# A change to a kernel

A Trainium2 kernel in raw Bass. Each change is traced through the code before it is run; then its result is given, and at the end why.

## The inputs

From the reference program:

~~~python
kernel_name = 'mk_dlrm_tower_d1_rec_r8_a25f33'
~~~

The reference program's inputs, by name, type and shape:

~~~text
dense_ctx: float32 [512, 16]
ids: int32 [512, 32]
tbl_0: float32 [125000, 64]
tbl_1: float32 [125000, 64]
tbl_2: float32 [125000, 64]
tbl_3: float32 [1250, 64]
tbl_4: float32 [1000, 64]
tbl_5: float32 [12500, 64]
tbl_6: float32 [12500, 64]
tbl_7: float32 [12500, 64]
tbl_8: float32 [1250, 64]
tbl_9: float32 [1250, 64]
tbl_10: float32 [1000, 64]
tbl_11: float32 [1250, 64]
tbl_12: float32 [1250, 64]
tbl_13: float32 [1000, 64]
tbl_14: float32 [1250, 64]
tbl_15: float32 [1250, 64]
tbl_16: float32 [1000, 64]
tbl_17: float32 [1250, 64]
tbl_18: float32 [1250, 64]
tbl_19: float32 [1000, 64]
tbl_20: float32 [1250, 64]
tbl_21: float32 [1250, 64]
tbl_22: float32 [1250, 64]
tbl_23: float32 [1250, 64]
tbl_24: float32 [1250, 64]
tbl_25: float32 [12500, 64]
tbl_26: float32 [1250, 64]
tbl_27: float32 [12500, 64]
tbl_28: float32 [12500, 64]
tbl_29: float32 [1250, 64]
tbl_30: float32 [12500, 64]
tbl_31: float32 [1250, 64]
W_top1: float32 [272, 512]
b_top1: float32 [512]
W_top2: float32 [512, 256]
b_top2: float32 [256]
W_top3: float32 [256, 1]
L0_rec_W0: float32 [128, 1024]
L0_rec_b0: float32 [128]
L0_rec_W1: float32 [128, 4096]
L0_rec_b1: float32 [128]
~~~

## The kernel

This version passes the check below. Lines that stand in the diff are not repeated here, as marked.

~~~python
import concourse.bass as bass
from concourse import mybir
from contextlib import ExitStack
import numpy as np
B = 512
M = 32
D = 64
O = 128
HALF = M // 2
SHIFTS = 4
LAST = 4
PAIRS = SHIFTS * HALF + LAST
GRAM = HALF // 2
COLS = PAIRS + GRAM + 1
VCOLS = PAIRS + 1
UNIT = 32
SUB = UNIT // 2
GROUP = 8
UNITS = 4
CHUNK = UNIT * UNITS
CHUNKS = B // CHUNK
# ... lines 22 to 32 stand in the diff
    with ExitStack() as ctx:
        def sb(name, cols, dt=F32):
            return ctx.enter_context(nc.sbuf_tensor(name, [128, cols], dt))
        def sem(name):
            return ctx.enter_context(nc.semaphore(name))
        def at(t, col, dims, part=0, parts=128):
            row = t[:, :].ap[0][0]
            return bass.AP(t[:, :].tensor, part * row + col, [[row, parts]] + dims)
        t_sb = sb("t_sb", 2 * COLS * CHUNK)
        coef = sb("coef", VCOLS * O)
        coef_t_at = COLS * CHUNK
        rows = sb("rows", UNITS * TILES * D)
        prod = [sb(f"prod{n}", SUB // 2 * 4 * COLS) for n in range(4)]
        xx = [sb(f"xx{n}", SUB * 2 * M) for n in range(2)]
        w1_sb = sb("w1_sb", M * O)
        w0p_sb = sb("w0p_sb", 4 * VCOLS)
# ... lines 49 to 55 stand in the diff
        y_sb = sb("y_sb", B)
        cin_bias = sb("cin_bias", 4)
        top_bias = sb("top_bias", 6)
        top3_sb = sb("top3_sb", 2)
        idx = sb("idx", ALL * TILES, I32)
        cross = coef
        pair_in, cross_in, base_in = 0, 2 * 4 * VCOLS, 2 * 4 * VCOLS + 4 * HALF * HALF
        ids_in = base_in + idx.shape[1]
        top1_at, top1d_at = 0, 2 * TOP1
        top2_at = top1d_at + TOP1
        dense_at = top2_at + 4 * TOP2
        z_at = dense_at + B
# ... lines 68 to 80 stand in the diff
        small_in_sb = sem("small_in_sb")
        top_in_sb = sem("top_in_sb")
# ... lines 83 to 89 stand in the diff
        prod_ready = sem("prod_ready")
        fills_ready = sem("fills_ready")
        w0_ready = sem("w0_ready")
# ... lines 93 to 102 stand in the diff
        coef_tr = sem("coef_tr")
        coef_ready = [sem(f"coef_ready{n}") for n in range(2)]
        l1_done, l1_ready = sem("l1_done"), sem("l1_ready")
# ... lines 106 to 116 stand in the diff
            if n > 0:
                eng.wait_ge(s, n)
        block = ctx.enter_context(nc.Block())
        @block.sync
        def _(sp):
            sp.dma_start(at(t_sb, ids_in, [[1, idx.shape[1]]]).bitcast(I32), ids).then_inc(ids_in_sb, 16)
            sp.dma_start(at(t_sb, pair_in, [[1, 2 * 4 * VCOLS]]), w0p).then_inc(w0p_in_sb, 16)
            for n, (x0, x1) in enumerate(zip(W1_PARTS, W1_PARTS[1:])):
                sp.dma_start(w1_sb[:, x0 * O:x1 * O], w1t[:, x0 * O:x1 * O]).then_inc(w1_in_sb[n], 16)
            sp.dma_start(at(t_sb, cross_in, [[1, 4 * HALF * HALF]]), w0x).then_inc(w0x_in_sb, 16)
            sp.dma_start(cin_bias[:, 0:2], cin_b).then_inc(small_in_sb, 16)
            sp.dma_start(top_bias[:, :], b_top).then_inc(small_in_sb, 16)
            sp.wait_ge(u_done, 2 * M)
            sp.dma_start(w0g_sb[:, :], w0g).then_inc(w0g_in_sb, 16)
# ... lines 131 to 138 stand in the diff
        def t_at(u):
            return u // UNITS % 2 * COLS * CHUNK + u % UNITS * UNIT
        def copier(group, p):
# ... lines 142 to 154 stand in the diff
            g = v // 2
            p, x0 = prod[2 * (u % 2) + g], g * SUB // 2 * 2 * M + HALF
            for n in range(GROUP // 2):
                j = GROUP // 2 * (v % 2) + n
                x = x0 + j * 2 * M
                for k in range(2):
                    for e in range(2):
                        y = (4 * j + 2 * k + e) * COLS
                        for r in range(2):
                            last = pe.matmul(bank(TG + 2 * (v % 2) + r, n * COLS, COLS, 32 * (2 * e + k), M),
                                             xx[u % 2][D * r:D * (r + 1), x:x + M],
                                             p[D * r:D * (r + 1), y:y + COLS], start=True, stop=True)
            return last
        def wide_group(pe, u, v):
            g = v // 2
            p, x0 = prod[2 * (u % 2) + g], g * SUB // 2 * 2 * M + HALF
            for n in range(2):
                for i in range(2):
                    j = 4 * (v % 2) + 2 * i + n
                    x, y = x0 + j * 2 * M, 4 * j * COLS
                    for k in range(2):
                        for r in range(2):
                            last = pe.matmul(bank(TG + 2 * (v % 2) + r, 2 * n * COLS, 2 * COLS, 32 * (2 * i + k), M),
                                             xx[u % 2][D * r:D * (r + 1), x:x + M],
                                             p[D * r:D * (r + 1), y + 2 * k * COLS:y + 2 * (k + 1) * COLS],
                                             start=True, stop=True)
            return last
        def t_group(pe, u, v):
            if v % 2 == 0:
                pe.wait_ge(gram_ready, 2 * u + v // 2 + 1)
                pe.wait_ge(prod_ready, 2 * u + v // 2 + 1)
            for n in range(2):
                wait(pe, t_copied[n], copied(n, 4 * u + v - 1))
            last = (narrow_group if u < UNITS else wide_group)(pe, u, v)
            last.then_inc(t_done, 1)
        def copy_t(eng, copy, n, u, v):
# ... lines 191 to 197 stand in the diff
                dst = at(t_sb, t_at(u) + v * GROUP // 2, [[CHUNK, COLS], [SUB, 2], [1, GROUP // 2]])
                copy(dst, src).then_inc(t_copied[n], 1)
            for p in range(2 if u >= UNITS else 0):
                if copier(4 * u + v, p) != n:
                    continue
                for e in range(2):
                    src = at(psum, (TG + 2 * (v % 2)) * BANK + e * COLS, [[1, COLS], [BANK, 2], [2 * COLS, 2]], D * p, D)
                    dst = at(t_sb, t_at(u) + v * GROUP + 4 * p, [[CHUNK, COLS], [2, 2], [1, 2]], D * e, D)
                    last = copy(dst, src)
                last.then_inc(t_copied[n], 1)
        def act_copy_t(act, u, v):
            copy_t(act, lambda o, i: act.activation(o, i, ACT.Copy), 0, u, v)
# ... lines 210 to 236 stand in the diff
            if n >= len(W_BANKS):
                by = W_BY[n - len(W_BANKS)]
                pe.wait_ge(u_copied[by], W_BY[:n - len(W_BANKS) + 1].count(by))
        def pair_product(pe, x):
            if x in W1_PARTS:
                pe.wait_ge(w1_in_sb[W1_PARTS.index(x)], 16)
            if x == 0:
                pe.wait_ge(w0_ready, 1)
            w_bank_free(pe, x)
            pe.matmul(bank(W_BANKS[x % len(W_BANKS)], 0, 4 * VCOLS), w1_sb[:, x * O:(x + 1) * O], w0p_sb[:, :],
                      start=True, stop=True).then_inc(u_done, 1)
        def cross_product(pe, x):
            if x == 0:
                pe.wait_ge(w0_ready, 2)
            w_bank_free(pe, M + x)
            k, y = divmod(x, HALF)
            c = (2 * k * HALF + y) * HALF
            pe.matmul(bank(W_BANKS[(M + x) % len(W_BANKS)], 0, HALF * HALF), w1_sb[:, x * O:(x + 1) * O],
                      w0x_sb[:, c:c + HALF * HALF], start=True, stop=True).then_inc(u_done, 1)
        def copy_pairs(eng, copy, x):
            eng.wait_ge(u_done, x + 1)
            src = at(psum, W_BANKS[x % len(W_BANKS)] * BANK, [[VCOLS, 4], [1, VCOLS]])
            copy(at(t_sb, coef_t_at + x, [[M, 4], [128, VCOLS]]), src).then_inc(u_copied[PAIR_BY[x]], 1)
        def copy_cross(eng, copy, x):
            eng.wait_ge(u_done, M + x + 1)
            copy(cross[:, x * HALF * HALF:(x + 1) * HALF * HALF],
                 bank(W_BANKS[(M + x) % len(W_BANKS)], 0, HALF * HALF)).then_inc(u_copied[CROSS_BY[x]], 1)
        XS, KS = HALF * HALF, HALF ** 3
        def add_cross(dve, e, i, k, dims, src, src_dims):
            dst = coef_t_at + i * 128 + 2 * M * e + HALF + HALF * k
            return dve.tensor_tensor(at(t_sb, dst, dims), at(t_sb, dst, dims),
                                     at(cross, k * KS + src, src_dims), ALU.add)
        def fold_first(dve, k):
            for e in range(2):
                add_cross(dve, e, 0, k, [[HALF * 128, SHIFTS], [128, HALF], [1, HALF]],
                          SHIFTS * e * HALF, [[HALF, SHIFTS], [XS, HALF], [1, HALF]])
                last = add_cross(dve, e, SHIFTS * HALF, k, [[128, LAST], [1, HALF]],
                                 LAST * e * XS + HALF // 2 * HALF, [[XS, LAST], [1, HALF]])
            last.then_inc(fold_step, 1)
        def fold_second(dve, k, shifts):
            for s in shifts:
                e, i = divmod(s, SHIFTS)
                for h, n in ((0, HALF - s), (HALF - s, s)) if s else ():
                    last = add_cross(dve, e, i * HALF + h, k, [[128, n], [1, HALF]],
                                     (h + s) % HALF * XS + (HALF - s) * HALF, [[XS, n], [1, HALF]])
            for e in range(2 if 0 in shifts else 0):
                last = add_cross(dve, e, SHIFTS * HALF, k, [[128, LAST], [1, HALF]],
                                 (HALF // 2 + LAST * e) * XS + HALF // 2 * HALF, [[XS, LAST], [1, HALF]])
            last.then_inc(fold_step, 1)
        def transpose_coef(pe, n):
            if n < HALF and n % 4 == 0:
                pe.wait_ge(fold_step, FOLDED + 1 + n // 4)
            if n >= 4:
                pe.wait_ge(coef_ready[COPIER[n - 4]], COPIER[:n - 3].count(COPIER[n - 4]))
            for i in range(4 * n, min(4 * n + 4, VCOLS)):
                c = coef_t_at + i * 128
                last = pe.matmul(bank(C_BANKS[n % 4], (i - 4 * n) * 128, 128), t_sb[:, c:c + 128],
                                 ident[:, :], is_transpose=True, start=True, stop=True)
            last.then_inc(coef_tr, 1)
        def copy_coef(eng, copy, n):
            eng.wait_ge(fold_step, 2 if n < HALF // 2 else FOLDED + SHIFTS)
# ... lines 298 to 342 stand in the diff
            return L2_LAST[j] if c == END else bank(TOP, j * CHUNK, CHUNK)
        def l3_out(c):
            return L3_LAST if c == END else bank(TOP, 2 * CHUNK, CHUNK, 0, 1)
# ... lines 346 to 359 stand in the diff
                for n in range(2):
                    w, z = top1_at + n * TOP1 + 128 * j, z_at + n * B + c * CHUNK
                    last = pe.matmul(l1_out(c, j), w1_sb[:, w:w + 128], w1_sb[:, z:z + CHUNK], start=False, stop=(n == 1))
                if c == END or j == TOP1 // 128 - 1:
                    last.then_inc(l1_done, 1)
        def l1_relu(act, c):
            for j in range(TOP1 // 128):
                act.wait_ge(l1_done, c + 1 + (j if c == END else 0))
                act.activation(hid1[c % 2][:, j * CHUNK:(j + 1) * CHUNK], l1_out(c, j), ACT.Relu,
                               bias=top_bias[:, j:j + 1]).then_inc(l1_ready, 1)
        def l2(pe, c):
            for j in range(TOP2 // 128):
                for n in range(TOP1 // 128):
                    if j == 0 and (c == END or n == 0):
                        pe.wait_ge(l1_ready, TOP1 // 128 * c + (n + 1 if c == END else TOP1 // 128))
                    w = top2_at + n * TOP2 + 128 * j
                    last = pe.matmul(l2_out(c, j), w1_sb[:, w:w + 128], hid1[c % 2][:, n * CHUNK:(n + 1) * CHUNK],
                                     start=(n == 0), stop=(n == 3))
                if c == END or j == TOP2 // 128 - 1:
                    last.then_inc(l2_done, 1)
        def l2_relu(act, c):
            for j in range(TOP2 // 128):
                act.wait_ge(l2_done, c + 1 + (j if c == END else 0))
                act.activation(hid2[c % 2][:, j * CHUNK:(j + 1) * CHUNK], l2_out(c, j), ACT.Relu,
                               bias=top_bias[:, 4 + j:5 + j]).then_inc(l2_ready, 1)
        def l3(pe, c):
            for n in range(TOP2 // 128):
                if c == END or n == 0:
                    pe.wait_ge(l2_ready, TOP2 // 128 * c + (n + 1 if c == END else TOP2 // 128))
                last = pe.matmul(l3_out(c), top3_sb[:, n:n + 1], hid2[c % 2][:, n * CHUNK:(n + 1) * CHUNK],
                                 start=(n == 0), stop=(n == 1))
            last.then_inc(l3_done, 1)
        def copy_y(act, c):
# ... lines 393 to 400 stand in the diff
            pool.wait_ge(ident_zero, 1)
            pool.affine_select(out=ident[:, :], in_=ident[:, :], compare_op=ALU.not_equal, fill=1.0, base=0,
                               pattern=[[-1, 128]], channel_multiplier=1).then_inc(ident_ready, 1)
# ... lines 404 to 417 stand in the diff
            for n in range(10):
# ... lines 419 to 467 stand in the diff
            l2(pe, END)
            l3(pe, END)
        @block.scalar
        def _(act):
            def plain(o, i):
# ... lines 473 to 531 stand in the diff
            l2_relu(act, END)
            copy_y(act, END)
        @block.vector
        def _(dve):
            dve.wait_ge(ids_in_sb, 32)
            n = idx.shape[1]
            dve.tensor_tensor(idx[:, :], at(t_sb, ids_in, [[1, n]]).bitcast(I32),
                              at(t_sb, base_in, [[1, n]]).bitcast(I32), ALU.add).then_inc(idx_ready, 1)
            dve.wait_ge(w0p_in_sb, 16)
            n = 4 * VCOLS
            dve.tensor_tensor(w0p_sb[:, :], t_sb[:, pair_in:pair_in + n], t_sb[:, pair_in + n:pair_in + 2 * n],
                              ALU.add).then_inc(w0_ready, 1)
            for n in range(8):
                last = dve.memset(at(prod[n // 2], COLS * (1 + SUB * (n % 2)) - 1, [[COLS, SUB]]), 1.0)
            last.then_inc(fills_ready, 1)
            dve.wait_ge(fills_ready, 1)
# ... lines 548 to 603 stand in the diff
        for k in range(2):
            at = [(h, (h + s) % HALF) for s in range(SHIFTS * e, SHIFTS * (e + 1)) for h in range(HALF)]
            at += [(h, h + HALF // 2) for h in range(LAST * e, LAST * (e + 1))]
            out[e, k] = np.array(at) + HALF * k
    return out.reshape(4, PAIRS, 2)
def kernel(**inputs):
    import concourse.bacc as bacc
    from concourse import mybir as _mybir
    from concourse.bass_utils import run_bass_kernel_spmd
    a = {name: np.asarray(x) for name, x in inputs.items()}
    tables = [a[f"tbl_{f}"] for f in range(M)]
    starts = np.cumsum([0] + [t.shape[0] for t in tables])[:-1].astype(np.int32)
    ids = np.concatenate([
        a["ids"][:CHUNK].reshape(UNITS, 2, TILES // 2, PER_GATHER, M).transpose(3, 4, 0, 2, 1).reshape(128, -1),
        a["ids"][CHUNK:].reshape(-1, TILES // 2, 2, 2, 2, M).transpose(2, 4, 5, 0, 1, 3).reshape(128, -1)], axis=1)
    base = np.ascontiguousarray(np.broadcast_to(np.tile(starts, PER_GATHER)[:, None], ids.shape))
    w0 = a["L0_rec_W0"].reshape(O, M, M)
    w1 = a["L0_rec_W1"].reshape(O, M, O)
    pairs = _pairs()
    w0p = np.zeros((O, 2, 4, VCOLS), w0.dtype)
    w0p[:, 0, :, :PAIRS] = w0[:, pairs[..., 0], pairs[..., 1]]
    other = pairs[..., 0] != pairs[..., 1]
    w0p[:, 1, :, :PAIRS][:, other] = w0[:, pairs[..., 1], pairs[..., 0]][:, other]
    w0p[:, 0, 0, PAIRS] = a["L0_rec_b0"]
    lo, hi = slice(0, HALF), slice(HALF, M)
    w0x = np.stack([w0[:, lo, hi], w0[:, hi, lo], w0[:, hi, lo].transpose(0, 2, 1), w0[:, lo, hi].transpose(0, 2, 1)], axis=1)
    w0g = w0.reshape(O, M, 2, 2, GRAM).transpose(3, 2, 1, 4, 0).reshape(128, GRAM * O)
    arrays = {
        "table": np.concatenate(tables, axis=0),
        "ids": ids,
        "base": base,
        "w1t": w1.transpose(2, 1, 0).reshape(O, M * O),
        "w0p": w0p.reshape(O, -1),
        "w0x": w0x.reshape(O, -1),
# ... lines 638 to 648 stand in the diff
    args = [nc.dram_tensor(name, x.shape, _mybir.dt.from_np(x.dtype), kind="ExternalInput").ap()
            for name, x in arrays.items()]
    out = nc.dram_tensor("out", (4, B // 4), _mybir.dt.float32, kind="ExternalOutput").ap()
    build(nc, *args, out)
    r = run_bass_kernel_spmd(nc, [arrays], core_ids=[0])
    return r.results[0]["out"].reshape(B, 1)
~~~

## The check

Each version is built for the chip and then run in the instruction-level simulator with its race detector on. The run must end, and the outputs must be finite and agree with the reference within bounds. A version can fail by a data race, a semaphore race, a deadlock, NaN or inf, wrong values, a read of memory that it has not written, or a refusal by the build. The simulator fills memory that was never written with NaN and refuses most reads of bytes that still belong to an earlier tile. The race detector takes semaphore waits and drains, with what follows from them, as order. Queue order serves between TensorE's matmuls and transposes, except in the row-tile case below; on another engine it does not order a compute instruction's write after an earlier compute instruction's read, whatever the distance. It also counts as data races, when nothing orders them, two engines on one PSUM bank and 32-partition quadrant, reads included; two matmuls from different row tiles of one tiling mode into one bank and quadrant; and two Pool instructions in which different Q7 cores both read or both write the same 16 partitions, the cores being counted from each operand's start partition. A wait on an engine's compute instruction covers its earlier compute instructions. Most reads of SBUF or PSUM bytes last written under another tensor's name are refused, padding included.

## Change 1, to the kernel above

~~~diff
--- before.py
+++ after.py
@@ -22,11 +22,11 @@
 ALL = CHUNKS * UNITS
 PER_GATHER = 128 // M
 TILES = UNIT // PER_GATHER
+BLOCKS = [(u, 2) for u in range(0, ALL - 2, 2)] + [(ALL - 2, 1), (ALL - 1, 1)]
 TOP1, TOP2 = 512, 256
 DENSE = 16
 BANK = 512
 W1_PARTS = (0, 2, 8, 16, 24, 32)
-LATE = 8
 def build(nc, table, ids, base, w1t, w0p, w0x, w0g, cin_b, top1, top1d, top2, top3, b_top, dense, out):
     F32, I32 = mybir.dt.float32, mybir.dt.int32
     ALU, ACT = mybir.AluOpType, mybir.ActivationFunctionType
@@ -49,7 +49,7 @@
         w0x_sb = sb("w0x_sb", 2 * 2 * HALF * HALF)
         w0g_sb = w0x_sb
         ident = sb("ident", 128)
-        stack = sb("stack", 3 * UNIT)
+        stack = [sb(f"stack{n}", UNIT * n) for n in (1, 2)]
         acc_sb = [sb(f"acc_sb{n}", 2 * O) for n in range(2)]
         hid1 = [sb(f"hid1_{n}", TOP1) for n in range(2)]
         hid2 = [sb(f"hid2_{n}", TOP2) for n in range(2)]
@@ -68,13 +68,14 @@
         psum = ctx.enter_context(nc.psum_tensor("psum", [128, 8 * BANK], F32))
         def bank(n, col=0, cols=BANK, part=0, parts=128):
             return psum[part:part + parts, n * BANK + col:n * BANK + col + cols]
-        XT = 0
-        SPARE = 1
+        XT = (0, 6)
+        ACC = 1
         TG = 2
-        TOP = 6
-        UNIT_ACC = (SPARE, TOP + 1)
-        C_BANKS = (TOP, TOP + 1, SPARE, TG)
-        W_BANKS = (TG, TG + 1, TG + 2, TG + 3, TOP, TOP + 1, SPARE)
+        TOP = 7
+        ACC_BANK = [ACC] * (len(BLOCKS) - 2) + [TOP, XT[0]]
+        Z_BANK = [TOP] * (len(BLOCKS) - 3) + [ACC, XT[1], XT[1]]
+        C_BANKS = (TOP, ACC, TG, TG + 1)
+        W_BANKS = (TG, TG + 1, TG + 2, TG + 3, ACC, TOP)
         ids_in_sb = sem("ids_in_sb")
         w0p_in_sb, w0x_in_sb = sem("w0p_in_sb"), sem("w0x_in_sb")
         w1_in_sb = [sem(f"w1_in_sb{n}") for n in range(len(W1_PARTS) - 1)]
@@ -83,7 +84,7 @@
         w0g_in_sb = sem("w0g_in_sb")
         idx_ready = sem("idx_ready")
         ident_zero, ident_ready = sem("ident_zero"), sem("ident_ready")
-        gathered = [sem(f"gathered{s}") for s in range(UNITS)]
+        gathered = [[sem(f"gathered{s}_{g}") for g in range(2)] for s in range(UNITS)]
         xt_done = sem("xt_done")
         xx_ready = sem("xx_ready")
         gram_ready = sem("gram_ready")
@@ -93,10 +94,10 @@
         bias_ready = sem("bias_ready")
         t_done = sem("t_done")
         t_copied = [sem(f"t_copied{p}") for p in range(2)]
-        unit_done = sem("unit_done")
+        block_done = sem("block_done")
         acc_copied = sem("acc_copied")
         z_done, z_copied = sem("z_done"), sem("z_copied")
-        stack_step, stack_ready = sem("stack_step"), sem("stack_ready")
+        stack_ready = sem("stack_ready")
         u_done = sem("u_done")
         u_copied = [sem(f"u_copied{n}") for n in range(2)]
         fold_step = sem("fold_step")
@@ -106,11 +107,11 @@
         l2_done, l2_ready = sem("l2_done"), sem("l2_ready")
         l3_done, l3_ready = sem("l3_done"), sem("l3_ready")
         stored = sem("stored")
-        PAIR_BY = [int(x % 3 == 1 and x < 24) for x in range(M)]
-        CROSS_BY = [int(x % 3 == 1 and 3 < x < 15) for x in range(M)]
+        PAIR_BY = [int(x in (1, 4, 7, 10, 17, 20, 23)) for x in range(M)]
+        CROSS_BY = [0] * M
         W_BY = PAIR_BY + CROSS_BY
         V_GROUPS = -(-VCOLS // 4)
-        COPIER = [0] * 8 + [(n + 1) % 2 for n in range(V_GROUPS - 8)]
+        COPIER = [0] * 8 + [n % 2 for n in range(8, V_GROUPS)]
         FOLDED = 3
         TOP_DMAS = 5
         def wait(eng, s, n):
@@ -131,8 +132,8 @@
             sp.dma_start(w1_sb[:, top1_at:top1_at + 2 * TOP1], top1).then_inc(top_in_sb, 16)
             sp.dma_start(w1_sb[:, top2_at:top2_at + 4 * TOP2], top2).then_inc(top_in_sb, 16)
             sp.dma_start(top3_sb[:, :], top3).then_inc(top_in_sb, 16)
-            sp.dma_start(w1_sb[0:DENSE, top1d_at:top1d_at + TOP1], top1d).then_inc(top_in_sb, 16)
-            sp.dma_start(w1_sb[0:DENSE, dense_at:dense_at + B], dense).then_inc(top_in_sb, 16)
+            sp.dma_start(w1_sb[:, top1d_at:top1d_at + TOP1], top1d).then_inc(top_in_sb, 16)
+            sp.dma_start(w1_sb[:, dense_at:dense_at + B], dense).then_inc(top_in_sb, 16)
             sp.wait_ge(l3_ready, CHUNKS)
             sp.dma_start(out, y_sb[0:1, :]).then_inc(stored, 16)
             sp.wait_ge(stored, 16)
@@ -142,13 +143,13 @@
             return int(p == 1 and group % 2 == 1)
         def copied(n, groups):
             return sum(copier(i, p) == n if i // 4 >= UNITS else p == n == 0 for i in range(groups) for p in range(2))
-        def transpose_rows(pe, u):
-            pe.wait_ge(gathered[u % UNITS], (u // UNITS + 1) * 16 * TILES)
-            wait(pe, xx_ready, 2 * u)
-            wait(pe, gram_ready, 2 * u)
-            for t in range(TILES // 2):
-                c = (u % UNITS * TILES + 2 * t) * D
-                last = pe.matmul(bank(XT, 128 * t, 128), rows[:, c:c + 2 * D], ident[:, :],
+        def transpose_rows(pe, u, g):
+            pe.wait_ge(gathered[u % UNITS][g], 16 * TILES // 2 * (u // UNITS + 1))
+            for ready in (xx_ready, prod_ready):
+                wait(pe, ready, 2 * (u - 1) + g + 1)
+            for t in range(TILES // 4):
+                c = (u % UNITS * TILES + TILES // 2 * g + 2 * t) * D
+                last = pe.matmul(bank(XT[g], 128 * t, 128), rows[:, c:c + 2 * D], ident[:, :],
                                  is_transpose=True, start=True, stop=True)
             last.then_inc(xt_done, 1)
         def narrow_group(pe, u, v):
@@ -191,7 +192,7 @@
             if u == UNITS and v < 2:
                 eng.wait_ge(coef_tr, V_GROUPS)
             if u >= 2 * UNITS:
-                eng.wait_ge(unit_done, u - 2 * UNITS + 1)
+                eng.wait_ge(block_done, (u - 2 * UNITS) // 2 + 1)
             eng.wait_ge(t_done, 4 * u + v + 1)
             if u < UNITS:
                 src = at(psum, (TG + 2 * (v % 2)) * BANK, [[1, COLS], [BANK, 2], [COLS, GROUP // 2]])
@@ -210,27 +211,28 @@
         def dve_copy_t(dve, u, v):
             copy_t(dve, dve.tensor_copy, 1, u, v)
         def act_xx(act, u, g):
-            act.wait_ge(xt_done, u + 1)
-            wait(act, t_done, 4 * (u - 1))
-            src = at(psum, XT * BANK + g * SUB // 2 * M, [[HALF, SUB], [0, 2], [1, HALF]])
+            act.wait_ge(xt_done, 2 * u + g + 1)
+            wait(act, t_done, 4 * (u - 2) + 2 * (g + 1))
+            src = at(psum, XT[g] * BANK, [[HALF, SUB], [0, 2], [1, HALF]])
             dst = at(xx[u % 2], g * SUB // 2 * 2 * M, [[M, SUB], [HALF, 2], [1, HALF]])
             act.activation(dst, src, ACT.Copy).then_inc(xx_ready, 1)
         def act_gram(act, u, g):
-            act.wait_ge(xt_done, u + 1)
+            act.wait_ge(xx_ready, 2 * u + g + 1)
             wait(act, t_done, 4 * (u - 2) + 2 * (g + 1))
-            src = at(psum, XT * BANK + g * SUB // 2 * M, [[HALF, SUB], [GRAM, 2], [1, GRAM]])
+            src = at(xx[u % 2], g * SUB // 2 * 2 * M, [[M, SUB], [GRAM, 2], [1, GRAM]])
             dst = at(prod[2 * (u % 2) + g], PAIRS, [[2 * COLS, SUB], [COLS, 2], [1, GRAM]])
             act.activation(dst, src, ACT.Copy).then_inc(gram_ready, 1)
         def products(dve, u, g):
             p, x, x0 = prod[2 * (u % 2) + g], xx[u % 2], g * SUB // 2 * 2 * M
+            dve.wait_ge(xt_done, 2 * u + g + 1)
             dve.wait_ge(xx_ready, 2 * u + g + 1)
             wait(dve, t_done, 4 * (u - 2) + 2 * (g + 1))
             for e in range(2):
                 dve.tensor_tensor(at(p, e * COLS, [[2 * COLS, SUB], [HALF, SHIFTS], [1, HALF]]),
-                                  at(x, x0, [[M, SUB], [0, SHIFTS], [1, HALF]]),
+                                  at(psum, XT[g] * BANK, [[HALF, SUB], [0, SHIFTS], [1, HALF]]),
                                   at(x, x0 + SHIFTS * e, [[M, SUB], [1, SHIFTS], [1, HALF]]), ALU.mult)
             dve.tensor_tensor(at(p, SHIFTS * HALF, [[2 * COLS, SUB], [COLS, 2], [1, LAST]]),
-                              at(x, x0, [[M, SUB], [LAST, 2], [1, LAST]]),
+                              at(psum, XT[g] * BANK, [[HALF, SUB], [LAST, 2], [1, LAST]]),
                               at(x, x0 + HALF // 2, [[M, SUB], [LAST, 2], [1, LAST]]), ALU.mult)\
                 .then_inc(prod_ready, 1)
         def w_bank_free(pe, n):
@@ -298,45 +300,59 @@
             c = min(4, VCOLS - 4 * n) * O
             eng.wait_ge(coef_tr, n + 1)
             copy(coef[:, 4 * n * O:4 * n * O + c], bank(C_BANKS[n % 4], 0, c)).then_inc(coef_ready[COPIER[n]], 1)
-        def unit_cin(pe, u, part):
+        def contract(pe, b, part):
+            u, units = BLOCKS[b]
             if part == 0:
                 for n in range(2):
-                    wait(pe, t_copied[n], copied(n, 4 * (u + 1)))
-                wait(pe, z_copied, u - 1)
+                    wait(pe, t_copied[n], copied(n, 4 * (u + units)))
+                if ACC_BANK[b] == ACC:
+                    wait(pe, acc_copied, b)
+                elif ACC_BANK[b] == TOP:
+                    pe.wait_ge(z_copied, b - 1)
                 for i in range(GRAM):
-                    unit_tile(pe, u, i % 4, 0, PAIRS + i, w0g_sb[:, i * O:(i + 1) * O], i < 4, i >= GRAM - 4)
+                    contract_tile(pe, b, i, GRAM, 0, PAIRS + i, w0g_sb[:, i * O:(i + 1) * O])
             for i in range(VCOLS * part // 4, VCOLS * (part + 1) // 4):
-                last = unit_tile(pe, u, i % 4, 1, i if i < PAIRS else COLS - 1, coef[:, i * O:(i + 1) * O],
-                                 i < 4, i >= VCOLS - 4)
+                last = contract_tile(pe, b, i, VCOLS, 1, i if i < PAIRS else COLS - 1, coef[:, i * O:(i + 1) * O])
             if part == 3:
-                last.then_inc(unit_done, 1)
-        def unit_tile(pe, u, j, n, col, w, start, stop):
-            c = t_at(u) + col * CHUNK
-            return pe.matmul(bank(UNIT_ACC[u % 2], n * O, O, UNIT * j, UNIT), t_sb[:, c:c + UNIT], w,
-                             start=start, stop=stop, tile_position=(0, UNIT * j))
-        def copy_acc(dve, u):
-            dve.wait_ge(unit_done, u + 1)
-            wait(dve, z_done, u - 1)
-            dve.tensor_copy(acc_sb[u % 2][:, :], bank(UNIT_ACC[u % 2], 0, 2 * O)).then_inc(acc_copied, 1)
-        def sum_z(pe, u):
-            if u == 0:
-                pe.wait_ge(stack_ready, 1)
-            pe.wait_ge(acc_copied, u + 1)
+                last.then_inc(block_done, 1)
+        def contract_tile(pe, b, i, n, half, col, w):
+            u, units = BLOCKS[b]
+            width = units * UNIT
+            places = 128 // width
+            c, j = t_at(u) + col * CHUNK, i % places * width
+            return pe.matmul(bank(ACC_BANK[b], half * O, O, j, width), t_sb[:, c:c + width], w,
+                             start=i < places, stop=i >= n - places, tile_position=(0, j))
+        def copy_acc(dve, b):
+            dve.wait_ge(block_done, b + 1)
+            wait(dve, z_done, b - 1)
+            dve.tensor_copy(acc_sb[b % 2][:, :], bank(ACC_BANK[b], 0, 2 * O)).then_inc(acc_copied, 1)
+        def z_out(b, n):
+            width = BLOCKS[b][1] * UNIT
+            return bank(Z_BANK[b], 2 * O + n * width, width)
+        def sum_z(pe, b):
+            if b == 0:
+                pe.wait_ge(stack_ready, 2)
+            pe.wait_ge(acc_copied, b + 1)
+            if Z_BANK[b] == TOP:
+                wait(pe, l3_ready, b // 2)
+            if b > 0 and Z_BANK[b - 1] == Z_BANK[b]:
+                pe.wait_ge(z_copied, b)
             for n in range(2):
-                last = pe.matmul(bank(UNIT_ACC[u % 2], 2 * O + n * UNIT, UNIT), acc_sb[u % 2][:, n * O:(n + 1) * O],
-                                 stack[:, 0:UNIT], start=True, stop=True)
+                last = pe.matmul(z_out(b, n), acc_sb[b % 2][:, n * O:(n + 1) * O], stack[BLOCKS[b][1] - 1][:, :],
+                                 start=True, stop=True)
             last.then_inc(z_done, 1)
-        def copy_z(act, u):
-            act.wait_ge(z_done, u + 1)
+        def copy_z(act, b):
+            act.wait_ge(z_done, b + 1)
+            u, units = BLOCKS[b]
             for n in range(2):
-                last = act.activation(at(w1_sb, z_at + n * B + u * UNIT, [[1, UNIT]]),
-                                      bank(UNIT_ACC[u % 2], 2 * O + n * UNIT, UNIT),
+                last = act.activation(at(w1_sb, z_at + n * B + u * UNIT, [[1, units * UNIT]]), z_out(b, n),
                                       ACT.Identity, bias=cin_bias[:, 2 + n:3 + n])
             last.then_inc(z_copied, 1)
         END = CHUNKS - 1
         L1_LAST = [bank(TG + j, 0, CHUNK) for j in range(TOP1 // 128)]
-        L2_LAST = [bank(XT, 0, CHUNK), bank(SPARE, 0, CHUNK)]
+        L2_LAST = [bank(XT[0], 0, CHUNK), bank(ACC, 0, CHUNK)]
         L3_LAST = bank(TG, 0, CHUNK, 0, 1)
+        Z_BLOCKS = [sum(u < UNITS * (c + 1) for u, units in BLOCKS) for c in range(CHUNKS)]
         def l1_out(c, j):
             return L1_LAST[j] if c == END else bank(TOP, j * CHUNK, CHUNK)
         def l2_out(c, j):
@@ -346,14 +362,12 @@
         def l1(pe, c):
             if c == 0:
                 pe.wait_ge(top_in_sb, TOP_DMAS * 16)
-            elif c < END:
-                pe.wait_ge(l3_ready, c)
             def dense_part(j):
-                pe.matmul(l1_out(c, j), w1_sb[0:DENSE, top1d_at + 128 * j:top1d_at + 128 * (j + 1)],
-                          w1_sb[0:DENSE, dense_at + c * CHUNK:dense_at + (c + 1) * CHUNK], start=True, stop=False)
+                pe.matmul(l1_out(c, j), w1_sb[:, top1d_at + 128 * j:top1d_at + 128 * (j + 1)],
+                          w1_sb[:, dense_at + c * CHUNK:dense_at + (c + 1) * CHUNK], start=True, stop=False)
             for j in range(TOP1 // 128 if c == END else 0):
                 dense_part(j)
-            pe.wait_ge(z_copied, UNITS * (c + 1))
+            pe.wait_ge(z_copied, Z_BLOCKS[c])
             for j in range(TOP1 // 128):
                 if c < END:
                     dense_part(j)
@@ -393,8 +407,8 @@
             act.wait_ge(l3_done, c + 1)
             act.activation(y_sb[0:1, c * CHUNK:(c + 1) * CHUNK], l3_out(c), ACT.Copy).then_inc(l3_ready, 1)
         def top_step(u, n):
-            c = u // UNITS - 1
-            return c if 0 <= c < END - 1 and u % UNITS == n else None
+            c = (u - n) // UNITS
+            return c if 0 <= c < END - 1 and u == UNITS * c + n else None
         @block.gpsimd
         def _(pool):
             pool.memset(ident[:, :], 0.0).then_inc(ident_zero, 1)
@@ -404,14 +418,14 @@
             pool.wait_ge(idx_ready, 1)
             for u in range(ALL):
                 s = u % UNITS
-                if u >= UNITS:
-                    pool.wait_ge(xt_done, u - UNITS + 1)
                 for n in range(TILES):
+                    if u >= UNITS and n % (TILES // 2) == 0:
+                        pool.wait_ge(xt_done, 2 * (u - UNITS) + n // (TILES // 2) + 1)
                     c = (s * TILES + n) * D
                     g = u * TILES + n
                     pool.indirect_dma_start(rows[:, c:c + D], None, table[:, :],
                                             bass.IndirectOffsetOnAxis(ap=idx[:, g:g + 1], axis=0))\
-                        .then_inc(gathered[s], 16)
+                        .then_inc(gathered[s][n // (TILES // 2)], 16)
         @block.tensor
         def _(pe):
             pe.wait_ge(ident_ready, 1)
@@ -419,49 +433,57 @@
                 pe.matmul(bank(TG, 0, 128), ident[:, :], ident[:, :], start=True, stop=True)
             for x in range(M):
                 pair_product(pe, x)
-                if x == 23:
-                    transpose_rows(pe, 0)
+                if x in (11, 21):
+                    transpose_rows(pe, 0, (11, 21).index(x))
             for x in range(M):
+                if x in (0, 10):
+                    transpose_rows(pe, 1, (0, 10).index(x))
                 cross_product(pe, x)
-                if x == 15:
-                    transpose_rows(pe, 1)
-            for n in range(2):
-                pe.wait_ge(u_copied[n], W_BY.count(n))
+                if x == 22:
+                    transpose_rows(pe, 2, 0)
+            pe.wait_ge(u_copied[0], W_BY.count(0))
             pe.wait_ge(fills_ready, 1)
             for v in range(4):
                 t_group(pe, 0, v)
-            transpose_rows(pe, 2)
             for n in range(V_GROUPS):
-                if C_BANKS[n % 4] == TG and n < 4:
+                if n == C_BANKS.index(TG):
                     pe.wait_ge(t_copied[0], copied(0, 3))
                 transpose_coef(pe, n)
+                if n == 10:
+                    transpose_rows(pe, 2, 1)
             for n in range(2):
                 pe.wait_ge(coef_ready[n], COPIER.count(n))
             pe.wait_ge(w0g_in_sb, 16)
             for u in range(1, ALL):
+                b = u // 2 - 1
+                if u == ALL - 1:
+                    contract(pe, b, 2)
                 for g in range(2):
                     t_group(pe, u, 2 * g)
                     t_group(pe, u, 2 * g + 1)
-                    if g == 1 and LATE <= u + 1 < ALL:
-                        transpose_rows(pe, u + 1)
-                    unit_cin(pe, u - 1, 2 * g)
-                    unit_cin(pe, u - 1, 2 * g + 1)
-                    if g == 0 and top_step(u, 2) is not None:
-                        l1(pe, top_step(u, 2))
-                    if g == 0 and top_step(u, 3) is not None:
-                        l3(pe, top_step(u, 3))
-                if u >= 2:
-                    sum_z(pe, u - 2)
-                if u + 2 < LATE:
-                    transpose_rows(pe, u + 2)
-                if top_step(u, 2) is not None:
-                    l2(pe, top_step(u, 2))
+                    if 2 < u + 1 < ALL:
+                        transpose_rows(pe, u + 1, g)
+                    if u < ALL - 1 and b >= 0:
+                        contract(pe, b, 2 * (u % 2) + g)
+                    if u == ALL - 1 and g == 0:
+                        contract(pe, b, 3)
+                        contract(pe, b + 1, 0)
+                    if g == 0 and top_step(u, 7) is not None:
+                        l1(pe, top_step(u, 7))
+                    if g == 1 and top_step(u, 7) is not None:
+                        l2(pe, top_step(u, 7))
+                    if g == 0 and top_step(u, 8) is not None:
+                        l3(pe, top_step(u, 8))
+                if u % 2 == 0 and b >= 1:
+                    sum_z(pe, b - 1)
+            for part in range(1, 4):
+                contract(pe, len(BLOCKS) - 2, part)
+            sum_z(pe, len(BLOCKS) - 3)
             for part in range(4):
-                unit_cin(pe, ALL - 1, part)
-                if part == 1:
-                    sum_z(pe, ALL - 2)
+                contract(pe, len(BLOCKS) - 1, part)
+            sum_z(pe, len(BLOCKS) - 2)
             l1(pe, END - 1)
-            sum_z(pe, ALL - 1)
+            sum_z(pe, len(BLOCKS) - 1)
             l2(pe, END - 1)
             l1(pe, END)
             l3(pe, END - 1)
@@ -473,59 +495,48 @@
                 return act.activation(o, i, ACT.Copy)
             act.dma_start(at(t_sb, base_in, [[1, idx.shape[1]]]).bitcast(I32), base).then_inc(ids_in_sb, 16)
             for x in range(M):
-                if x == 25:
-                    for g in range(2):
-                        act_xx(act, 0, g)
-                if x == 28:
-                    for g in range(2):
-                        act_gram(act, 0, g)
+                if x in (14, 24):
+                    act_xx(act, 0, (14, 24).index(x))
+                    act_gram(act, 0, (14, 24).index(x))
                 if PAIR_BY[x] == 0:
                     copy_pairs(act, plain, x)
             for x in range(M):
-                if x == 17:
-                    for g in range(2):
-                        act_xx(act, 1, g)
-                if x == 20:
-                    for g in range(2):
-                        act_gram(act, 1, g)
-                if CROSS_BY[x] == 0:
-                    copy_cross(act, plain, x)
+                if x in (2, 12):
+                    act_xx(act, 1, (2, 12).index(x))
+                    act_gram(act, 1, (2, 12).index(x))
+                copy_cross(act, plain, x)
             for v in range(4):
                 act_copy_t(act, 0, v)
             for n in range(V_GROUPS):
-                if n == 3:
-                    for g in range(2):
-                        act_xx(act, 2, g)
-                if n == 10:
-                    for g in range(2):
-                        act_gram(act, 2, g)
+                if n == 2:
+                    act_xx(act, 2, 0)
+                if n == 6:
+                    act_gram(act, 2, 0)
                 if COPIER[n] == 0:
                     copy_coef(act, plain, n)
+                if n == 14:
+                    act_xx(act, 2, 1)
+            act_gram(act, 2, 1)
             act.wait_ge(bias_ready, 1)
             for u in range(1, ALL):
                 for g in range(2):
                     act_copy_t(act, u, 2 * g)
                     act_copy_t(act, u, 2 * g + 1)
-                    if 2 < u + 1 < LATE:
-                        act_gram(act, u + 1, g)
-                    if g == 0 and top_step(u, 2) is not None:
-                        l1_relu(act, top_step(u, 2))
-                    if g == 0 and top_step(u, 3) is not None:
-                        copy_y(act, top_step(u, 3))
-                if LATE <= u + 1 < ALL:
-                    for g in range(2):
+                    if 2 < u + 1 < ALL:
                         act_xx(act, u + 1, g)
                         act_gram(act, u + 1, g)
-                if u >= 2:
-                    copy_z(act, u - 2)
-                if u + 2 < LATE:
-                    for g in range(2):
-                        act_xx(act, u + 2, g)
-                if top_step(u, 2) is not None:
-                    l2_relu(act, top_step(u, 2))
-            copy_z(act, ALL - 2)
+                    if g == 0 and top_step(u, 7) is not None:
+                        l1_relu(act, top_step(u, 7))
+                    if g == 1 and top_step(u, 7) is not None:
+                        l2_relu(act, top_step(u, 7))
+                    if g == 0 and top_step(u, 8) is not None:
+                        copy_y(act, top_step(u, 8))
+                if u % 2 == 0 and u >= 4:
+                    copy_z(act, u // 2 - 2)
+            copy_z(act, len(BLOCKS) - 3)
+            copy_z(act, len(BLOCKS) - 2)
             l1_relu(act, END - 1)
-            copy_z(act, ALL - 1)
+            copy_z(act, len(BLOCKS) - 1)
             l2_relu(act, END - 1)
             l1_relu(act, END)
             copy_y(act, END - 1)
@@ -548,56 +559,50 @@
             for x in range(M):
                 if PAIR_BY[x] == 1:
                     copy_pairs(dve, dve.tensor_copy, x)
-                if x == 13:
+                if x == 10:
                     dve.wait_ge(w0x_in_sb, 16)
                     n = HALF * HALF
                     dve.tensor_tensor(at(w0x_sb, 0, [[2 * n, 2], [n, 2], [1, n]]),
                                       at(t_sb, cross_in, [[n, 2], [0, 2], [1, n]]),
                                       at(t_sb, cross_in + 2 * n, [[n, 2], [0, 2], [1, n]]), ALU.add).then_inc(w0_ready, 1)
-            products(dve, 0, 0)
+                    products(dve, 0, 0)
             products(dve, 0, 1)
-            for x in range(M):
-                if CROSS_BY[x] == 1:
-                    copy_cross(dve, dve.tensor_copy, x)
+            dve.wait_ge(ident_ready, 1)
+            dve.tensor_tensor(stack[1][:, :], ident[:, 0:2 * UNIT], ident[:, 2 * UNIT:4 * UNIT], ALU.add)\
+                .then_inc(stack_ready, 1)
+            products(dve, 1, 0)
+            dve.wait_ge(stack_ready, 1)
+            dve.tensor_tensor(stack[0][:, :], stack[1][:, 0:UNIT], stack[1][:, UNIT:2 * UNIT], ALU.add)\
+                .then_inc(stack_ready, 1)
+            dve.wait_ge(small_in_sb, 32)
+            dve.tensor_scalar(cin_bias[:, 2:4], cin_bias[:, 0:2], float(D), None, ALU.mult).then_inc(bias_ready, 1)
+            products(dve, 1, 1)
             for n in range(2):
                 dve.wait_ge(u_copied[n], W_BY[:M + HALF].count(n))
             fold_first(dve, 0)
             dve.wait_ge(fold_step, 1)
             fold_second(dve, 0, range(2 * SHIFTS))
-            products(dve, 1, 0)
             for n in range(2):
                 dve.wait_ge(u_copied[n], W_BY.count(n))
             fold_first(dve, 1)
             dve.wait_ge(fold_step, FOLDED)
             for i in range(SHIFTS):
                 fold_second(dve, 1, (i, SHIFTS + i))
-            copies = [n for n in range(V_GROUPS) if COPIER[n] == 1]
-            for n in copies[:2]:
-                copy_coef(dve, dve.tensor_copy, n)
-            products(dve, 1, 1)
-            for n in copies[2:]:
-                copy_coef(dve, dve.tensor_copy, n)
-            dve.wait_ge(ident_ready, 1)
-            dve.tensor_tensor(at(stack, UNIT, [[UNIT, 2], [1, UNIT]]), at(ident, 0, [[UNIT, 2], [1, UNIT]]),
-                              at(ident, 2 * UNIT, [[UNIT, 2], [1, UNIT]]), ALU.add).then_inc(stack_step, 1)
-            dve.wait_ge(stack_step, 1)
-            dve.tensor_tensor(stack[:, 0:UNIT], stack[:, UNIT:2 * UNIT], stack[:, 2 * UNIT:3 * UNIT], ALU.add)\
-                .then_inc(stack_ready, 1)
-            dve.wait_ge(small_in_sb, 32)
-            dve.tensor_scalar(cin_bias[:, 2:4], cin_bias[:, 0:2], float(D), None, ALU.mult).then_inc(bias_ready, 1)
+            for n in range(V_GROUPS):
+                if COPIER[n] == 1:
+                    copy_coef(dve, dve.tensor_copy, n)
+            for g in range(2):
+                products(dve, 2, g)
             for u in range(1, ALL):
+                if u % 2 == 0 and u >= 4:
+                    copy_acc(dve, u // 2 - 2)
                 for g in range(2):
                     if u >= UNITS:
                         dve_copy_t(dve, u, 2 * g + 1)
-                    if u + 1 < LATE:
+                    if 2 < u + 1 < ALL:
                         products(dve, u + 1, g)
-                    if u >= 2 and g == 0:
-                        copy_acc(dve, u - 2)
-                for g in range(2):
-                    if LATE <= u + 1 < ALL:
-                        products(dve, u + 1, g)
-            copy_acc(dve, ALL - 2)
-            copy_acc(dve, ALL - 1)
+            for b in range(len(BLOCKS) - 3, len(BLOCKS)):
+                copy_acc(dve, b)
 def _pairs():
     out = np.zeros((2, 2, PAIRS, 2), np.int64)
     for e in range(2):
@@ -638,11 +643,11 @@
         "w0g": w0g,
         "cin_b": np.stack([a["L0_rec_b0"], a["L0_rec_b1"]], axis=1),
         "top1": a["W_top1"][:2 * O].reshape(2, O, TOP1).transpose(1, 0, 2).reshape(O, -1),
-        "top1d": a["W_top1"][2 * O:],
+        "top1d": np.pad(a["W_top1"][2 * O:], ((0, 128 - DENSE), (0, 0))),
         "top2": a["W_top2"].reshape(4, 128, TOP2).transpose(1, 0, 2).reshape(128, -1),
         "top3": a["W_top3"].reshape(2, 128).T,
         "b_top": np.concatenate([a["b_top1"].reshape(4, 128), a["b_top2"].reshape(2, 128)], axis=0).T,
-        "dense": a["dense_ctx"].T,
+        "dense": np.pad(a["dense_ctx"].T, ((0, 128 - DENSE), (0, 0))),
     }
     arrays = {name: np.ascontiguousarray(x) for name, x in arrays.items()}
     nc = bacc.Bacc("TRN2", target_bir_lowering=False, num_devices=1)
~~~

### Trace

1. Hunks in order.
- `BLOCKS` is added and `LATE` dropped. `stack` splits into `stack1` [128,32] and `stack2` [128,64].
- PSUM map: XT=(0,6), ACC=1, TG=2..5, TOP=7. New `ACC_BANK`, `Z_BANK`, `C_BANKS`=(7,1,2,3), `W_BANKS`=(2,3,4,5,1,7).
- `gathered` gets two semaphores per slot. `unit_done` becomes `block_done`, and `stack_step` goes.
- `PAIR_BY`, `CROSS_BY`, `COPIER` are redrawn. The dense DMAs take 128 rows.
- `transpose_rows` works by half. `act_gram` reads `xx`. `products` reads one PSUM operand.
- `contract`, `copy_acc`, `sum_z`, `copy_z` work by block. `l1` loses its `l3_ready` wait. `top_step`, the gathers and all engine loops are rescheduled. The host pads `top1d` and `dense`.

2. Constants. ALL=16, TILES=8, PAIRS=68, GRAM=8, COLS=77, VCOLS=69, V_GROUPS=18. BLOCKS has 9 entries: u=0,2,..,12 with two units, then 14 and 15 with one. ACC_BANK=[1]*7+[7,0]; Z_BANK=[7]*6+[1,6,6]; Z_BLOCKS=[2,4,6,9].

3. Gathers. Four gathers of 16 give 64 per half; `transpose_rows` waits `16 * TILES // 2 * (u // UNITS + 1)`, so 64, 128 and so on. Reuse waits `xt_done` at `2 * (u - UNITS) + half + 1`, which follows the PE's wait on the full count, so increments of two rounds never mix. PE order of `xt_done` is (0,0),(0,1),(1,0),(1,1),(2,0),(2,1), then in unit order, matching the count.

4. Do two engines meet in XT[g]? `act_xx` reads after `xt_done`. `products` waits `xx_ready, 2 * u + g + 1`, so it reads after ACT. `act_gram` no longer touches PSUM. The next transpose waits both `xx_ready` and `prod_ready` at 2(u-1)+g+1. For (3,0) that is 5, the increments of (2,0). Closed. Each tensor_tensor has one PSUM input, within VectorE's limit of one in the Trainium skill's PSUM page.

5. Values of the new reads. Transposing 2 pairs of tiles fills 256 columns, which is 16 groups of HALF. `xx` holds each group twice at stride M, so gram's `[[M, SUB], [GRAM, 2], [1, GRAM]]` picks the same 16 values. RAW on ACT is guarded by its wait on `xx_ready`. Reuse of `xx[u%2]` waits t_done 4(u-2)+2(g+1); that t_group had waited gram_ready and prod_ready, so all readers are covered.

6. Startup progress. PE transposes (0,0) after pair 11. ACT reaches `act_xx(0,0)` before copying 14, needing PE only through 13; pair 13 needs copy 7 by DVE, made before DVE's stop at x=10. DVE then waits xx_ready 1, which ACT gives. Pair 16 needs copy 10, already made. (0,1): PE after 21, ACT at 24, DVE after 23. Unit 1: PE at cross 0 needs prod_ready 1; ACT at 2; DVE `products(1,0)` follows. PE at cross 10 needs prod_ready 2; ACT at 12. (2,0) after cross 22 needs prod_ready 3. No cycle.

7. Dropped wait: before `t_group(0)` only `u_copied[0]` is waited. Are DVE's copies covered? DVE's last is x=23; `w_bank_free` for n=29 waits u_copied[1] at 7. The total is 7. Closed.

8. Coefficient phase. n=0,1 use banks 7 and 1, free after step 7. n=2,3 use banks 2 and 3, last filled by group 2. The wait at `C_BANKS.index(TG)`=2 asks copied(0,3)=3, so groups 0..2 are read. Later n wait the copier of n-4. ACT `act_xx(2,1)` after n=14 needs the transpose after PE's n=10, which asks xx_ready 4 and prod_ready 4, both earlier. DVE copies 9,11,13,15,17 and then does both `products(2,g)`. It closes.

9. `contract` layout. u is even, so u and u+1 are adjacent 32-column pieces of one chunk buffer and width 64 is contiguous. For two units, outputs sit at partitions 0 or 64 with tile_position (0,0) or (0,64), and for one unit at 0, 32, 64 or 96; K=128, so one row tile. Starts are i=0,1 for two units and i=0..3 for one. Does the second half's start spoil the first? The Trainium skill's PSUM page says the start clears bits, not data, over the bank and quadrants; the GRAM half has finished by then. Good.

10. Schedule of blocks. u=2 gives b=0 parts 0,1; u=3 parts 2,3; u=4,5 b=1; u=14 b=6 parts 0,1. At u=15: part 2 first, then part 3 and block 7 part 0. The rest follows after the loop. All four parts appear once for b=0..8. `contract(1,0)` waits acc_copied 1; DVE makes it at the start of u=4, from block_done 1 at the end of PE's u=3.

11. Reuse of `t_sb`: u=8,9 wait block_done 1, u=10,11 wait 2, u=14,15 wait 4 (block 3, units 6,7). Exact.

12. Bank 7. sum_z(0) and (1) come at u=4,6. l1(0) at u=7 waits z_copied 2; l2(0) follows in u=7 and l3(0) at u=8. sum_z(2), later in u=8, waits l3_ready 1 and z_copied 2. Is `l1`'s removed wait missed? l1(1) at u=11 comes after sum_z(2), whose wait the PE has passed, and it waits z_copied 4. sum_z(4) at u=12 waits l3_ready 2, so l1(2) is covered. contract(7,0) waits z_copied 6, and sum_z(7) waits acc_copied 8 before l1(2) writes there. Closed.

13. Tail banks. sum_z(6) goes to bank 1 after acc_copied 7. contract(8) uses bank 0; its readers of unit 15 ended before t_group(15) passed prod_ready. sum_z(7) uses bank 6 likewise. sum_z(8) shares bank 6 and waits z_copied 8. l1(3) takes banks 2..5 after contract(8,0)'s t_copied for 64 groups. l2(3) takes bank 0 (acc_copied 9) and bank 1 (z_copied 9).

14. ACT tail: copy_z(6), copy_z(7), l1_relu(2), copy_z(8), l2_relu(2). PE: sum_z(6), contract(8), sum_z(7), l1(2), sum_z(8), l2(2). Same order. DVE's copy_acc(6,7,8) need z_done 5, 6, 7; sum_z(6) precedes the block_done 9 that copy_acc(8) needs. No cycle.

15. `stack2`[p,m] is 1 for p%64=m and `stack1` for p%32=m; the second add waits stack_ready 1, the PE waits 2. Both are written whole. Padded `top1d` (128,512) and `dense` (128,512) match w1_sb slices; the zero rows add nothing. 3072+2*512=4096 fits w1_sb.

16. Weighing. No fault was met. The riskiest new access is the z and top sharing of bank 7 after the dropped `l3_ready` wait; `wait(pe, l3_ready, b // 2)` in `sum_z` closes it. The remaining doubt is a builder rule for 64-wide column tiles. The forecast is a pass.

Verdict before the run: it passes the check (chance of passing: 88 in 100).

### Result

The version passed the check. It also gave the right result on a Trainium2 chip.

## Why change 1 passed

A near version failed with a semaphore race:

~~~text
SemaphoreRace: PE (I-524) waits for semaphore $114 gathered0 >= 64, which can be met by Pool (I-82) (incremented it to 16), Pool (I-85) (incremented it to 32), Pool (I-88) (incremented it to 48), Pool (I-91) (incremented it to 64) and also by Pool (I-94) (incremented it to 80), Pool (I-97) (incremented it to 96), Pool (I-100) (incremented it to 112), Pool (I-103) (incremented it to 128): on hardware the wait may pass after either.
~~~

From that version to this one:

~~~diff
--- before.py
+++ after.py
@@ -85,5 +85,5 @@
         idx_ready = sem("idx_ready")
         ident_zero, ident_ready = sem("ident_zero"), sem("ident_ready")
-        gathered = [sem(f"gathered{s}") for s in range(UNITS)]
+        gathered = [[sem(f"gathered{s}_{g}") for g in range(2)] for s in range(UNITS)]
         xt_done = sem("xt_done")
         xx_ready = sem("xx_ready")
@@ -145,6 +145,6 @@
             return sum(copier(i, p) == n if i // 4 >= UNITS else p == n == 0 for i in range(groups) for p in range(2))
         def transpose_rows(pe, u, g):
-            pe.wait_ge(gathered[u % UNITS], 16 * (u // UNITS * TILES + TILES // 2 * (g + 1)))
-            for ready in (xx_ready, gram_ready, prod_ready):
+            pe.wait_ge(gathered[u % UNITS][g], 16 * TILES // 2 * (u // UNITS + 1))
+            for ready in (xx_ready, prod_ready):
                 wait(pe, ready, 2 * (u - 1) + g + 1)
             for t in range(TILES // 4):
@@ -218,7 +218,7 @@
             act.activation(dst, src, ACT.Copy).then_inc(xx_ready, 1)
         def act_gram(act, u, g):
-            act.wait_ge(xt_done, 2 * u + g + 1)
+            act.wait_ge(xx_ready, 2 * u + g + 1)
             wait(act, t_done, 4 * (u - 2) + 2 * (g + 1))
-            src = at(psum, XT[g] * BANK, [[HALF, SUB], [GRAM, 2], [1, GRAM]])
+            src = at(xx[u % 2], g * SUB // 2 * 2 * M, [[M, SUB], [GRAM, 2], [1, GRAM]])
             dst = at(prod[2 * (u % 2) + g], PAIRS, [[2 * COLS, SUB], [COLS, 2], [1, GRAM]])
             act.activation(dst, src, ACT.Copy).then_inc(gram_ready, 1)
@@ -335,5 +335,5 @@
             pe.wait_ge(acc_copied, b + 1)
             if Z_BANK[b] == TOP:
-                wait(pe, l3_ready, (b - 1) // 2 - 1 + 1 if b % 2 == 0 else b // 2)
+                wait(pe, l3_ready, b // 2)
             if b > 0 and Z_BANK[b - 1] == Z_BANK[b]:
                 pe.wait_ge(z_copied, b)
@@ -426,5 +426,5 @@
                     pool.indirect_dma_start(rows[:, c:c + D], None, table[:, :],
                                             bass.IndirectOffsetOnAxis(ap=idx[:, g:g + 1], axis=0))\
-                        .then_inc(gathered[s], 16)
+                        .then_inc(gathered[s][n // (TILES // 2)], 16)
         @block.tensor
         def _(pe):
~~~

The easiest place to break was the gather handshake. PE now transposes half a unit as soon as four of its eight gathers have landed.

In the near version both halves incremented `gathered[s]`. PE waited there for `16 * (u // UNITS * TILES + TILES // 2 * (g + 1))`, which is 64 for unit 0, half 0. Nothing held Pool's second four gathers back, so the message lists I-82 to I-91 (16 to 64) and also I-94 to I-103 (80 to 128) as able to meet `gathered0 >= 64`. The rule is in the message and in the Trainium skill's DMA page: DMAs in flight together on one semaphore can fill each other's count, so a partial count does not say whose bytes landed.

Here `.then_inc(gathered[s][n // (TILES // 2)], 16)` gives each half its own semaphore. The wait `16 * TILES // 2 * (u // UNITS + 1)` is then the full sum of every gather issued on it so far. The next round's gathers on that semaphore wait for `xt_done` at `2 * (u - UNITS) + n // (TILES // 2) + 1`. PE raises that only after passing its own wait, so rounds cannot mix.

The near version's `l3_ready` count in `sum_z` was also lower: 0 for b=2 and 1 for b=4, against 1 and 2 here. Its effect alone is not run.

The trace in hindsight. The forecast was right. Step 3 decided it: four gathers of 16 make 64 per half, and the `xt_done` wait keeps rounds apart. It closes exactly the place where the near version failed, though step 16 ranked the bank 7 sharing as riskier. Step 12's count also holds: `wait(pe, l3_ready, b // 2)` gives 1 at b=2 and 2 at b=4, where the near version asked 0 and 1. The pass settles step 16's doubt about a builder rule for 64-wide column tiles: the build took `tile_position=(0, j)` with j=0 and 64. The chip run gave the right result too. No step rested on left-out lines.

To carry over. When a consumer is changed to start on part of a batch of DMAs, check that its wait equals the total of all DMAs that can be in flight on that semaphore; otherwise give each part its own semaphore, with reuse held back until the wait has passed or the increments it counts have all arrived, or hold the later part back in the same way.
